# A change to a kernel

A Trainium2 kernel in raw Bass. Each change is traced through the code before it is run; then its result is given, and at the end why.

## The inputs

From the reference program:

~~~python
kernel_name = 'mk_perceiver_d1_seqx_r4_7b0d8c'
~~~

The reference program's inputs, by name, type and shape:

~~~text
x: float32 [32, 32, 256]
ctx_1024: float32 [32, 257, 256]
L0_xattn_Wq: float32 [1024, 256]
L0_xattn_bq: float32 [1024]
L0_xattn_Wk: float32 [1024, 256]
L0_xattn_bk: float32 [1024]
L0_xattn_Wv: float32 [1024, 256]
L0_xattn_bv: float32 [1024]
L0_xattn_Wo: float32 [256, 1024]
L0_xattn_bo: float32 [256]
L0_attn_Wq: float32 [256, 256]
L0_attn_Wk: float32 [256, 256]
L0_attn_Wv: float32 [256, 256]
L0_attn_Wo: float32 [256, 256]
L0_ffn_gate_w: float32 [8, 256]
L0_ffn_w_gate: float32 [8, 256, 352]
L0_ffn_w_up: float32 [8, 256, 352]
L0_ffn_w_down: float32 [8, 352, 256]
L0_ffn_sw_gate: float32 [256, 704]
L0_ffn_sw_up: float32 [256, 704]
L0_ffn_sw_down: float32 [704, 256]
~~~

## The kernel

This version passes the check below. Parts that the changes do not touch are left out, as marked.

~~~python
from contextlib import ExitStack
import numpy as np
import concourse.bass as bass
from concourse import mybir
F32 = mybir.dt.float32
F32R = mybir.dt.float32r
ALU = mybir.AluOpType
ACT = mybir.ActivationFunctionType
AX = mybir.AxisListType
P = 128
D = 256
KC = D // P
B, T = 32, 32
NK = 257
NKP = NK + 1
H, DK = 16, 64
HP = H // 2
LH, LD = 16, 16
LV = LD + 2
GB = 8
NG = B // GB
GR = GB * T
RT = GR // P
ROWS = B * T
TILES = ROWS // P
E, FE = 8, 352
SHARED_TILES = -(-2 * FE // P)
# ... lines 28 to 33 stand in the diff
LN_EPS = 1e-5
EPS = 1e-6
ROUTE_SCALE = 2.5
U_QP, U_ATT, U_O = 0, 16, 20
NU = 21
# ... lines 39 to 41 left out
NEXT = ("xn1", "qb")
LINEAR = ("xn2", "lq", "lk", "v", "sc0", "pv0", "sc1", "pv1", "ot", "y")
FULL = LINEAR + ("xn1", "qb", "xn3", "log", "ct")
LAST = LINEAR + ("xn3", "log", "ct")
WITH_HIGH = ("xn1", "xn2", "lq", "lk", "ot", "xn3")
TAIL = 2 * GB
# ... lines 48 to 55 stand in the diff
    def before(self, u):
        return self.base + self.units.index(u)
    def high(self, u):
        return self.base_high + self.highs.index(u) + 1
    def at(self, slot):
        return [u for u in self.units if SLOT[u] == slot]
def side_of(g):
    if isinstance(g, int):
        assert g == 0
# ... lines 65 to 71 stand in the diff
    def add(self, ins):
        ins.then_inc(self.sem, 1)
        self.n += 1
    def wait(self):
        self.eng.wait_ge(self.sem, self.base + self.n)
# ... lines 77 to 79 left out
def build(nc, a, out):
    ctx = ExitStack()
    with ctx:
        def sem(name):
            return ctx.enter_context(nc.semaphore(name))
        place = {"at": 16512}
        def at(offset, name, shape, dt):
            return nc.alloc_sbuf_tensor_at(name, shape, dt, offset=offset)
        def sb(name, shape, dt):
            offset = place["at"]
            place["at"] = (offset + int(np.prod(shape[1:])) * 4 + 31) // 32 * 32
            return at(offset, name, shape, dt)
        ident = sb("ident", [P, P], F32)
# ... lines 93 to 108 left out
        comb = sb("comb", [P, RT, E], F32)
        PHASE = place["at"]
        bqk = sb("bqk", [H, 1], F32)
        wqb_h = sb("wqb_h", [P, KC, H], F32R)
        wqb_l = sb("wqb_l", [P, KC, H], F32R)
# ... lines 114 to 123 left out
        xg = sb("xg", [P, RT, D], F32)
# ... lines 125 to 127 left out
        vaug = sb("vaug", [P, RT, LH, LV], F32)
# ... lines 129 to 132 left out
        SF = place["at"]
        fm = sb("fm", [P, 2, KC, GR], F32)
        combT = at(SF, "combT", [E, GR], F32)
        qb_sb = at(SF + 1024, "qb_sb", [H, GR], F32)
        SA = place["at"]
        x2s = at(SA, "x2s", [P, 2, KC, GR], F32R)
        am = at(SA, "am", [P, RT, LH, T], F32)
# ... lines 140 to 157 left out
        RA = place["at"]
# ... lines 159 to 167 left out
        RB = RA + 16384
# ... lines 169 to 178 left out
        cl_h = at(RB + 50176, "cl_h", [B, D], F32R)
        cl_l = at(RB + 51200, "cl_l", [B, D], F32R)
        bk_sb = at(RB + 52224, "bk_sb", [P, HP], F32)
        bkd = at(RB + 52288, "bkd", [P, HP, H], F32)
        wqb = at(RB + 52800, "wqb", [P, KC, H], F32)
# ... lines 184 to 206 stand in the diff
        ft_d = nc.dram_tensor("xt_scratch", [NG, P, 2, KC, GR], F32).ap()
        cb_d = nc.dram_tensor("comb_scratch", [E, FE // CB, ROWS], F32).ap()
        def bank3(i, n):
            return ps[:, i, :].rearrange("p (n c) -> p n c", n=n)
        def head(t, h):
            return t[:, :, :, T * h:T * h + T]
        def by_batch(ap):
            return ap.rearrange("p k (b q) -> p k b q", q=T)
        def diag(ap, j):
            flat = ap.rearrange("p a h -> p (a h)")
            return flat[:, j:j + (HP - 1) * (H + 2) + 1:H + 2]
        def groups(eng, body):
# ... lines 219 to 230 stand in the diff
        setup_pe = sem("setup_pe")
        setup_dve = sem("setup_dve")
        whi = sem("weight_high")
# ... lines 234 to 243 left out
        made = sem("unit_made")
        high = sem("unit_high")
        drained = sem("unit_drained")
        side_made = sem("side_unit_made")
        side_high = sem("side_unit_high")
        side_drained = sem("side_unit_drained")
# ... lines 250 to 273 left out
        logit_sub = sem("logits_less_max")
        logit_exp = sem("logits_exp")
        comb_ready = sem("comb_ready")
# ... lines 277 to 283 stand in the diff
        fw_split = sem("ffn_weights_split")
        gu_made = sem("gate_up_made")
        silu_done = sem("silu_done")
        h_mid = sem("h_unweighted_done")
        h_done = sem("h_done")
        h_hi = sem("h_high")
        h_lo = sem("h_low")
        down_done = sem("down_done")
# ... lines 292 to 295 left out
        def f32(ap):
            return ap.bitcast(F32)
        N_CONST = 5
        NUNITS = 2 * FTILES
# ... lines 300 to 309 left out
        LN_LAST = 2 + 3 * (NG - 1)
        block = ctx.enter_context(nc.Block())
        @block.sync
        def _(sp):
# ... lines 314 to 318 left out
            sp.dma_start(xn[:], a["x"][0:GR, :].rearrange("(r p) d -> p r d", p=P)).then_inc(xn_ld, 16)
# ... lines 320 to 326 left out
            sp.dma_start(xg[:], a["x"][0:GR, :].rearrange("(r p) d -> p r d", p=P)).then_inc(xg_ld, 16)
            sp.wait_ge(wlo, 1)
            for j, src in enumerate((cl_h, cl_h, cl_l)):
                sp.dma_start(c3_d[:, j, :], f32(src[:])).then_inc(c3_stored, 16)
            sp.wait_ge(c3_stored, 48)
            with sp.Fori(0, NG) as g:
# ... lines 333 to 337 left out
                for b in range(GB + 1):
# ... lines 339 to 343 left out
                    if b > 0:
                        sp.wait_ge(cn_split, 2 * n)
                        sp.dma_start(cn_raw[:], a["ctx"][bass.ds(n - 1, 1), 0:2 * P, :].rearrange(
                            "o (k p) d -> p (o k) d", p=P)).then_inc(cn_ld, 16)
                        s = (b - 1) % 2
# ... lines 349 to 366 stand in the diff
                    r = j * 2 + s
                    t = r + SHARED_TILES
                    sp.wait_ge(fw_split, 2 * (t - 1))
                    sp.dma_start(fw_raw[s][:], a["ffn"][bass.ds(t, 1)].rearrange("o p w -> p (o w)")
                                 ).then_inc(fw_ld[s], 16)
                    sp.wait_ge(h_done, 2 * (t - 1))
                    for k in range(P // CB):
                        sp.dma_start(cw[s][CB * k:CB * (k + 1), :],
                                     cb_d.rearrange("e r t -> (e r) t")[bass.ds(r * (P // CB) + k, 1), :]
                                     .partition_broadcast(CB).rearrange("p o t -> p (o t)")
                                     ).then_inc(comb_ld[s], 16)
# ... lines 378 to 383 left out
        def _(pool):
            def round_high(dst, src):
                return nc.gpsimd.tensor_tensor(dst, src, zero[:, 0:1].broadcast_to(list(src.shape)), ALU.add)
# ... lines 387 to 390 left out
            st.link(nc.gpsimd.affine_select(out=ident[:], in_=ident[:], compare_op=ALU.not_equal, fill=1.0,
                                            base=0, pattern=[[-1, P]], channel_multiplier=1))
# ... lines 393 to 398 left out
            st.link(nc.gpsimd.affine_select(out=lower[:], in_=lower[:], compare_op=ALU.is_gt, fill=0.0,
                                            base=0, pattern=[[1, E], [-1, E]], channel_multiplier=0))
            for t in (wv_h, wv_l):
                nc.gpsimd.memset(f32(t[:, :, :, DK:2 * DK]), 0.0).then_inc(ct_split, 1)
            nc.gpsimd.memset(vaug[:, :, :, LD:LD + 1], 1.0).then_inc(cn_split, 2)
            nc.gpsimd.memset(vaug[:, :, :, LD + 1:LV], 0.0).then_inc(scores_made, 4)
            nc.gpsimd.memset(combT[:], 0.0).then_inc(u_made, 4)
            nc.gpsimd.memset(rsm[:], 0.0).then_inc(x2_stored, 16)
            nc.gpsimd.memset(rank[:], 0.0).then_inc(x3_stored, 16)
            nc.gpsimd.memset(comb[:], 0.0).then_inc(cb_stored, 16)
# ... lines 409 to 412 left out
            def head_queries(r, g, side):
                pool.wait_ge(f_sum, g + 1)
                if r:
                    pool.wait_ge(side_made, side.count("sc0"))
                nc.gpsimd.tensor_tensor(qx[1][:], fm[:, 0, 1, None, r * P:(r + 1) * P].broadcast_to([P, LH // KC, P]),
                                        of_head[:, :, None].broadcast_to([P, LH // KC, P]), ALU.mult
                                        ).then_inc(f_ready, 1)
            def split_ct(n):
# ... lines 421 to 423 left out
                round_high(flat[0], flat[2]).then_inc(ct_split, 1)
                pool.wait_ge(ct_split, 2 * n + 3)
                nc.gpsimd.tensor_tensor(flat[1], flat[2], f32(flat[0]), ALU.subtract).then_inc(ct_split, 1)
            def split_cn(n):
# ... lines 428 to 430 left out
                round_high(flat[0], flat[2]).then_inc(cn_split, 1)
                pool.wait_ge(cn_split, 2 * n + 3)
                nc.gpsimd.tensor_tensor(flat[1], flat[2], f32(flat[0]), ALU.subtract).then_inc(cn_split, 1)
            root(1)
            def group(g):
# ... lines 436 to 444 left out
                for b in range(GB):
# ... lines 446 to 450 left out
                    if b == 3 and full:
                        head_queries(1, g - 1, side)
                    if b == 5:
                        root(ln + 1)
                    if b == 6 and full:
                        root(ln + 2)
# ... lines 457 to 481 stand in the diff
                return nc.scalar.activation(dst, src, ACT.Identity)
            act.wait_ge(weight_ld[0], 32)
            copy(cl_h[:], cl_raw[:]).then_inc(whi, 1)
            act.wait_ge(const_ld, 16 * N_CONST)
            copy(gate_h[:], gateT[:]).then_inc(whi, 1)
            for i, (hi, raw) in enumerate((
# ... lines 488 to 492 left out
                copy(hi, raw).then_inc(whi, 1)
            act.wait_ge(setup_dve, 4)
            copy(wqb_h[:], wqb[:]).then_inc(whi, 1)
# ... lines 496 to 502 stand in the diff
                    act.wait_ge(side_drained, side.count(u))
                    act.dma_start(qb_d[bass.ds(g, 1)].rearrange("o h r -> (o h) r"), qb_sb[:]
                                  ).then_inc(qb_stored, 16)
                elif u == "xn2":
                    act.wait_ge(x3_stored, 16 * (g + 1))
                    copy(x2s[:, 0], src).then_inc(side_high, 1)
                elif u in ("lq", "lk"):
                    nc.scalar.activation(fa[:, int(u == "lk")], src, ACT.Abs).then_inc(side_high, 1)
# ... lines 511 to 516 left out
                elif u == "ot":
                    copy(ot_h[:], src).then_inc(side_high, 1)
                elif u == "y":
                    act.wait_ge(side_drained, side.count(u))
                    act.dma_start(x2_d[bass.ds(g * GR, GR), :].rearrange("(r p) d -> p r d", p=P), xg[:]
                                  ).then_inc(x2_stored, 16)
# ... lines 523 to 528 stand in the diff
                    act.wait_ge(logit_sub, g + 1)
                    nc.scalar.activation(rl[:], rl[:], ACT.Exp).then_inc(logit_exp, 1)
                elif u == "ct":
                    act.wait_ge(side_drained, side.count(u))
                    act.dma_start(cb_d[:, :, bass.ds(g * GR, GR)],
                                  combT[:, None, :].broadcast_to([E, FE // CB, GR])).then_inc(cb_stored, 16)
            side_unit(FIRST_SIDE, "xn1", 0)
            side_unit(FIRST_SIDE, "qb", 0)
            def group(g):
                side = side_of(g)
                def high_part(u, dst, src, bias=None):
                    act.wait_ge(made, g * NU + u + 1)
# ... lines 541 to 544 left out
                if len(side.units) > 2:
                    act.wait_ge(made, g * NU)
# ... lines 547 to 564 left out
                def slot(k):
                    for u in side.at(k):
                        side_unit(side, u, g + 1 if u in NEXT else g - 1)
                    if k == 9:
                        if len(side.units) > 2:
                            act.wait_ge(side_made, side.count("ot"))
                        act.dma_start(xn[:], a["x"][bass.ds((g + 1) * GR, GR), :].rearrange(
                            "(r p) d -> p r d", p=P)).then_inc(xn_ld, 16)
                    if k == 15 and len(side.units) > 2:
                        act.wait_ge(x2_stored, 16 * (g + 1))
# ... lines 575 to 582 left out
                for b in range(GB):
                    for k in range(2):
                        act.wait_ge(pt_made, g * (3 * GB) + 3 * b + k + 1)
                        copy(pt_h[:, k, :], ps[:, 4 + k, :]).then_inc(pt_hi, 1)
                    act.wait_ge(pt_made, g * (3 * GB) + 3 * b + 3)
                    copy(pl3[:], ps[0:3, UB, :]).then_inc(pt_hi, 1)
# ... lines 589 to 591 left out
                    for dt in range(KC):
                        act.wait_ge(u_made, g * (2 * GB) + 4 + 2 * b + dt + 1)
                        copy(qu_h[:, dt, b, :], ps[:, UB, :]).then_inc(u_hi, 1)
# ... lines 595 to 597 left out
                for i in range(4):
                    high_part(U_ATT + i, [at_h[:, 2 * i + k, :] for k in range(2)],
                              [bank3(ATT_BANK[i], 2)[:, k, :] for k in range(2)],
                              [bv_sb[:, 2 * i + k:2 * i + k + 1] for k in range(2)])
# ... lines 602 to 622 stand in the diff
        @block.vector
        def _(dve):
            V = nc.vector
# ... lines 626 to 634 left out
            def row_stats(steps, x):
                for r in range(RT):
                    steps.add(V.bn_stats(stats[:, r, :], x[:, r, :]))
                steps.wait()
                steps.add(V.memset(lnt[:, 3, :], 0.0))
                for r in range(RT):
                    steps.add(V.bn_aggr(mv[:, r, :], stats[:, r, :]))
                steps.wait()
                V.tensor_scalar(lnt[:, 0, :], mv[:, :, 1], LN_EPS, None, ALU.add).then_inc(ln_var, 1)
            def normalize_rows(steps, n, x):
                dve.wait_ge(ln_y, n)
                steps.link(V.tensor_tensor(lnt[:, 3, :], lnt[:, 2, :], lnt[:, 2, :], ALU.mult))
                steps.link(V.tensor_tensor(lnt[:, 3, :], lnt[:, 3, :], lnt[:, 0, :], ALU.mult))
                steps.link(V.tensor_scalar(lnt[:, 3, :], lnt[:, 3, :], -0.5, 1.5, ALU.mult, ALU.add))
                steps.link(V.tensor_tensor(lnt[:, 3, :], lnt[:, 2, :], lnt[:, 3, :], ALU.mult))
                for r in range(RT):
                    V.tensor_scalar(xn[:, r, :], x[:, r, :], mv[:, r, 0:1], lnt[:, 3, r:r + 1],
                                    ALU.subtract, ALU.mult).then_inc(xn_ready, 1)
            def features(g):
                dve.wait_ge(f_ln, g + 1)
                fl = [t[:].rearrange("p j k r -> p (j k r)") for t in (fm, fa)]
                V.scalar_tensor_tensor(fl[0], fl[0], EPS, fl[1], ALU.add, ALU.add).then_inc(f_sum, 1)
                dve.wait_ge(f_sum, g + 1)
            def head_queries(r):
                V.tensor_tensor(qx[0][:], fm[:, 0, 0, None, r * P:(r + 1) * P].broadcast_to([P, LH // KC, P]),
# ... lines 660 to 666 stand in the diff
                    dve.wait_ge(side_made, side.count(u))
                if u in ("xn1", "xn2", "xn3", "ot"):
# ... lines 669 to 675 stand in the diff
                        dve.wait_ge(cb_stored, 16 * (g + 1))
                        dve.wait_ge(qb_stored, 16 * (g + 2))
                    V.tensor_scalar(fm[:, int(u == "lk")], src, 0.0, None, ALU.max).then_inc(side_drained, 1)
                elif u == "v":
# ... lines 680 to 691 stand in the diff
                                    den[:, 1, r, :, None].broadcast_to([P, LH, LD]), ALU.mult
                                    ).then_inc(side_drained, 1)
                elif u == "y":
                    V.tensor_tensor(xg[:], src, xg[:], ALU.add).then_inc(side_drained, 1)
# ... lines 696 to 706 stand in the diff
                V.tensor_copy(rsm[:, 3, :], rsm[:, 0, :]).then_inc(logit_sub, 1)
            def route(steps, g):
                dve.wait_ge(logit_exp, g + 1)
                steps.link(V.tensor_reduce(rsm[:, 1, :], rl[:], AX.X, ALU.add))
                steps.link(V.reciprocal(rsm[:, 1, :], rsm[:, 1, :]))
                steps.link(V.tensor_tensor(rl[:], rl[:], wide(rsm[:, 1, :]), ALU.mult))
                of_e = rl[:, :, :, None].broadcast_to([P, RT, E, E])
                of_f = rl[:, :, None, :].broadcast_to([P, RT, E, E])
                steps.add(V.tensor_tensor(rgt[:], of_f, of_e, ALU.is_gt))
                steps.link(V.tensor_tensor(req[:], of_f, of_e, ALU.is_equal))
                steps.link(V.tensor_tensor(req[:], req[:], lower[:, None].broadcast_to([P, RT, E, E]), ALU.mult))
                steps.link(V.tensor_tensor(rgt[:], rgt[:], req[:], ALU.add))
                steps.link(V.tensor_reduce(rank[:], rgt[:], AX.X, ALU.add))
                steps.link(V.tensor_scalar(rank[:], rank[:], 1.5, None, ALU.is_lt))
                steps.link(V.tensor_tensor(rl[:], rl[:], rank[:], ALU.mult))
                steps.link(V.tensor_reduce(rsm[:, 2, :], rl[:], AX.X, ALU.add))
                steps.link(V.tensor_scalar(rsm[:, 2, :], rsm[:, 2, :], 1e-20, None, ALU.add))
                steps.link(V.reciprocal(rsm[:, 2, :], rsm[:, 2, :]))
                steps.link(V.tensor_scalar(rsm[:, 2, :], rsm[:, 2, :], ROUTE_SCALE, None, ALU.mult))
                V.tensor_tensor(comb[:], rl[:], wide(rsm[:, 2, :]), ALU.mult).then_inc(comb_ready, 1)
# ... lines 727 to 732 left out
            V.tensor_tensor(cl_l[:], cl_raw[:], f32(cl_h[:]), ALU.subtract).then_inc(wlo, 1)
            dve.wait_ge(whi, 2)
            V.tensor_tensor(gate_l[:], gateT[:], f32(gate_h[:]), ALU.subtract).then_inc(wlo, 1)
# ... lines 736 to 739 left out
            for i, (lo_, raw, hi) in enumerate((
# ... lines 741 to 746 left out
                V.tensor_tensor(lo_, raw, f32(hi), ALU.subtract).then_inc(wlo, 1)
            side_unit(first, FIRST_SIDE, "xn1", 0)
            side_unit(first, FIRST_SIDE, "qb", 0)
            def group(g):
# ... lines 751 to 757 left out
                def low_part(u, dst, src, hi, bias=None):
                    dve.wait_ge(high, g * N_HIGH + HIGH_OF[u])
                    for k in range(len(dst)):
                        if bias is None:
                            ins = V.tensor_tensor(dst[k], src[k], f32(hi[k]), ALU.subtract)
                        else:
                            ins = V.scalar_tensor_tensor(dst[k], src[k], bias[k], f32(hi[k]), ALU.add, ALU.subtract)
# ... lines 765 to 772 left out
                for i in range(QU):
                    dve.wait_ge(q_high, g * QU + i + 1)
                    for k in range(2):
                        hp = 2 * i + k
                        ins = V.scalar_tensor_tensor(q_l[:, hp, :], bank3(i, 2)[:, k, :], bq_sb[:, hp:hp + 1],
# ... lines 778 to 810 left out
                for b in range(GB):
# ... lines 812 to 827 left out
                    elif full:
                        dve.wait_ge(side_made, side.count("xn1"))
                        normalize_rows(steps, ln + 2, xg)
                    for dt in range(KC):
                        dve.wait_ge(u_hi, g * (2 * GB) + 2 * b + dt + 1)
                        V.tensor_tensor(qu_l[:, dt, b, :], ps[:, UB, :], f32(qu_h[:, dt, b, :]),
                                        ALU.subtract).then_inc(u_lo, 1)
# ... lines 835 to 851 left out
                dve.wait_ge(made, g * NU + U_O + 1)
                V.tensor_tensor(xg[:], bank3(O_BANK, RT), xg[:], ALU.add).then_inc(drained, 1)
                dve.wait_ge(drained, g * NU + U_O + 1)
                assert steps.n == (DVE_G if full else DVE_0), (full, steps.n)
            dve.wait_ge(c3_stored, 48)
            groups(dve, group)
# ... lines 858 to 899 stand in the diff
            dve.wait_ge(fx_ld, 16)
            for r in range(TILES):
                if r % 2 == 0:
                    dve.wait_ge(fy_made, r // 2 + 1)
                V.tensor_tensor(fy[:, r, :], ps[:, 4 + r // 2, (r % 2) * D:(r % 2 + 1) * D], fx[:, r, :],
                                ALU.add).then_inc(fy_ready, 1)
        @block.tensor
        def _(pe):
            mm = nc.tensor.matmul
            def mm3(dst, w, x, start, stop):
                mm(dst, w[0], x[0], start=start, stop=False)
                mm(dst, w[0], x[1], start=False, stop=False)
                return mm(dst, w[1], x[0], start=False, stop=stop)
# ... lines 913 to 935 left out
            def side_waits(side, u, g, ln):
                if u != side.units[0] or side is not FIRST_SIDE:
                    pe.wait_ge(side_drained, side.before(u))
                if u in ("xn1", "xn2", "xn3"):
                    pe.wait_ge(xn_ready, RT * ln)
                elif u in ("sc0", "sc1"):
                    pe.wait_ge(f_ready, 4 * g + 2 * int(u[2]) + 2)
# ... lines 943 to 955 stand in the diff
                elif u == "v":
                    for r in range(RT):
                        w = slice(r * P, (r + 1) * P)
                        for kc in range(KC):
                            ins = mm3(bank[:, r * D:(r + 1) * D], (x2s[:, 0, kc, w], x2s[:, 1, kc, w]),
                                      (lw_h[:, 2, kc, :], lw_l[:, 2, kc, :]), kc == 0, kc == 1)
                elif u in ("sc0", "sc1"):
                    r = int(u[2])
# ... lines 964 to 977 stand in the diff
                elif u == "y":
                    for r in range(RT):
                        w = slice(r * P, (r + 1) * P)
                        for kc in range(KC):
                            ins = mm3(bank[:, r * D:(r + 1) * D], (ot_h[:, kc, w], ot_l[:, kc, w]),
                                      (lw_h[:, 3, kc, :], lw_l[:, 3, kc, :]), kc == 0, kc == 1)
                elif u == "log":
                    for r in range(RT):
                        w = slice(r * P, (r + 1) * P)
                        for kc in range(KC):
                            ins = mm3(bank[:, r * E:(r + 1) * E], (x2s[:, 0, kc, w], x2s[:, 1, kc, w]),
# ... lines 989 to 995 stand in the diff
            pe.wait_ge(wlo, 9)
            pe.wait_ge(setup_dve, 5)
            side_waits(FIRST_SIDE, "qb", 0, 1)
            side_unit(FIRST_SIDE, "qb")
            pe.wait_ge(side_drained, 2)
# ... lines 1001 to 1011 left out
            def group(g):
# ... lines 1013 to 1025 left out
                for h in range(H):
                    if full and h == 1:
                        pe.wait_ge(drained, g * NU)
                    if full and h == 3:
                        pe.wait_ge(side_drained, side.base)
                    if h >= 4:
                        pe.wait_ge(drained, g * NU + U_QP + h - 3)
                    pe.wait_ge(q_drained, g * QU + h // 4 + 1)
                    rows = slice(DK * (h % 2), DK * (h % 2) + DK)
# ... lines 1035 to 1039 left out
                    ins.then_inc(made, 1)
# ... lines 1041 to 1077 left out
                for b in range(GB):
# ... lines 1079 to 1087 left out
                    for dt in range(KC):
                        units = side.at(2 * b + dt)
                        def waits():
                            for u in units:
                                side_waits(side, u, g + 1 if u in NEXT else g - 1, lns.get(u))
# ... lines 1093 to 1104 left out
                for i in range(4):
                    if i == 3:
                        pe.wait_ge(drained, g * NU + U_ATT + 1)
# ... lines 1108 to 1115 left out
                    ins.then_inc(made, 1)
# ... lines 1117 to 1120 left out
                pe.wait_ge(drained, g * NU + U_ATT + 4)
                for r in range(RT):
                    w = slice(r * P, (r + 1) * P)
                    for hp in range(HP):
                        ins = mm3(ps[:, O_BANK, r * D:(r + 1) * D], (at_h[:, hp, w], at_l[:, hp, w]),
                                  (wo_h[:, hp, :], wo_l[:, hp, :]), hp == 0, hp == HP - 1)
# ... lines 1127 to 1164 stand in the diff
                    ins = nc.tensor.transpose(ps[:, 4 + r // 2, (r % 2) * D + dt * P:(r % 2) * D + (dt + 1) * P],
                                              fo[:, dt, r * P:(r + 1) * P], ident[:])
                if r % 2:
                    ins.then_inc(fy_made, 1)
def kernel(**inputs):
# ... lines 1170 to 1179 left out
    def tiles(gate, up, down):
# ... lines 1181 to 1186 left out
        rows = _np.zeros((128 * n, 256), down.dtype)
# ... lines 1188 to 1221 left out
~~~

## The check

Each version is built for the chip and then run in the instruction-level simulator with its race detector on. The run must end, and the outputs must be finite and agree with the reference within bounds. A version can fail by a data race, a semaphore race, a deadlock, NaN or inf, wrong values, a read of memory that it has not written, or a refusal by the build. The simulator fills memory that was never written with NaN and refuses most reads of bytes that still belong to an earlier tile. The race detector takes semaphore waits and drains, with what follows from them, as order. Queue order serves between TensorE's matmuls and transposes, except in the row-tile case below; on another engine it does not order a compute instruction's write after an earlier compute instruction's read, whatever the distance. It also counts as data races, when nothing orders them, two engines on one PSUM bank and 32-partition quadrant, reads included; two matmuls from different row tiles of one tiling mode into one bank and quadrant; and two Pool instructions in which different Q7 cores both read or both write the same 16 partitions, the cores being counted from each operand's start partition. A wait on an engine's compute instruction covers its earlier compute instructions. Most reads of SBUF or PSUM bytes last written under another tensor's name are refused, padding included.

## Change 1, to the kernel above

~~~diff
--- before.py
+++ after.py
@@ -28,6 +28,7 @@
 ROUTED_TILES = E * FE // P
 FTILES = SHARED_TILES + ROUTED_TILES
 FW = 2 * KC * P + D
+EARLY = 5
 CB = 32
 HALF = 512
 SCALE = 1.0 / 8.0
@@ -48,8 +49,8 @@
 SLOT = {"xn2": 0, "lq": 1, "lk": 2, "v": 3, "sc0": 5, "pv0": 6, "sc1": 7, "pv1": 8, "ot": 9, "y": 10,
         "xn1": 12, "qb": 13, "xn3": 14, "log": 15, "ct": TAIL}
 class Side:
-    def __init__(self, units, base, base_high):
-        self.units, self.base, self.base_high = units, base, base_high
+    def __init__(self, units, base, base_high, bank=7):
+        self.units, self.base, self.base_high, self.bank = units, base, base_high, bank
         self.highs = [u for u in units if u in WITH_HIGH]
     def count(self, u):
         return self.base + self.units.index(u) + 1
@@ -65,7 +66,11 @@
         return Side(NEXT, len(NEXT), 1)
     return Side(FULL, (g - 1) * len(FULL) + 2 * len(NEXT), (g - 1) * 6 + 2)
 FIRST_SIDE = Side(NEXT, 0, 0)
-LAST_SIDE = Side(LAST, (NG - 1) * len(FULL) + 2 * len(NEXT), (NG - 1) * 6 + 2)
+LAST_SIDE = Side(LAST, (NG - 1) * len(FULL) + 2 * len(NEXT), (NG - 1) * 6 + 2, bank=1)
+def ffn_unit(u):
+    return (u % EARLY, u // EARLY) if u < 2 * EARLY else (u // 2, u % 2)
+def ffn_slot(t):
+    return t if t < EARLY else t % 2
 class Steps:
     def __init__(self, eng, sem, base=0):
         self.eng, self.sem, self.base, self.n = eng, sem, base, 0
@@ -184,23 +189,25 @@
         gateT = at(RB + 52928, "gateT", [P, KC, E], F32)
         assert END <= nc.sbuf_usable_end, (END, nc.sbuf_usable_end)
         place["at"] = RA
-        fts = sb("fts", [P, 2, KC, ROWS], F32R)
-        fw_raw = [sb(f"fw_raw{s}", [P, FW], F32) for s in range(2)]
-        fw_h = [sb(f"fw_h{s}", [P, FW], F32R) for s in range(2)]
-        fw_l = [sb(f"fw_l{s}", [P, FW], F32R) for s in range(2)]
-        cw = [sb(f"comb_rows{s}", [P, ROWS], F32) for s in range(2)]
-        assert place["at"] <= nc.sbuf_usable_end, place["at"]
-        place["at"] = PHASE
-        fx = sb("fx", [P, TILES, D], F32)
         sg = [sb(f"sg{s}", [P, HALF], F32) for s in range(2)]
         hm = [sb(f"hm{s}", [P, HALF], F32) for s in range(2)]
         hh = [sb(f"hh{s}", [P, HALF], F32R) for s in range(2)]
         hl = [sb(f"hl{s}", [P, HALF], F32R) for s in range(2)]
+        assert place["at"] <= RB, place["at"]
+        place["at"] = RB
+        fts = sb("fts", [P, 2, KC, ROWS], F32R)
+        fw_raw = [sb(f"fw_raw{s}", [P, FW], F32) for s in range(2)]
+        cw = [sb(f"comb_rows{s}", [P, ROWS], F32) for s in range(2)]
+        fw_h = [sb(f"fw_h{s}", [P, FW], F32R) for s in range(EARLY)]
+        fw_l = [sb(f"fw_l{s}", [P, FW], F32R) for s in range(EARLY)]
+        assert place["at"] <= nc.sbuf_usable_end, place["at"]
+        place["at"] = PHASE
+        fx = sb("fx", [P, TILES, D], F32)
         fo = sb("fo", [P, KC, ROWS], F32)
         fy = sb("fy", [P, TILES, D], F32)
         assert place["at"] <= SA, place["at"]
         ps = ctx.enter_context(nc.psum_tensor("ps", [P, 8, 512], F32))
-        UB, SIDE = 6, 7
+        UB = 6
         c3_d = nc.dram_tensor("c3_scratch", [B, 3, D], F32).ap()
         qb_d = nc.dram_tensor("qb_scratch", [NG + 1, H, GR], F32).ap()
         x2_d = nc.dram_tensor("x2_scratch", [ROWS, D], F32).ap()
@@ -219,12 +226,11 @@
             body(0)
             with eng.Fori(1, NG) as g:
                 body(g)
-        def for_tiles(eng, tile):
-            for t in range(SHARED_TILES):
-                tile(t, t % 2)
+        def for_routed(eng, unit):
             with eng.Fori(0, ROUTED_TILES // 2) as j:
                 for s in range(2):
-                    tile(j * 2 + SHARED_TILES + s, s)
+                    for half in range(2):
+                        unit(j * 4 + 2 * SHARED_TILES + 2 * s + half, half, half, s, j)
         const_ld = sem("const_loaded")
         weight_ld = [sem(f"weight_loaded{i}") for i in range(6)]
         mask_ready = sem("mask_ready")
@@ -277,7 +283,7 @@
         x2_stored = sem("x2_stored")
         x3_stored = sem("xt_stored")
         cb_stored = sem("comb_stored")
-        ft_ld = sem("ffn_xT_loaded")
+        ft_ld = [sem(f"ffn_xT_loaded{h}") for h in range(2)]
         fx_ld = sem("ffn_x_loaded")
         comb_ld = [sem(f"comb_loaded{s}") for s in range(2)]
         fw_ld = [sem(f"ffn_weights_loaded{s}") for s in range(2)]
@@ -349,18 +355,19 @@
                         sp.wait_ge(u_made, 2 * n)
                         sp.dma_start(f32(c3[s][:]), c3_d[bass.ds(n - 1, 1)].rearrange("o j d -> (o j) d")
                                      ).then_inc(c3_ld[s], 16)
-            sp.wait_ge(drained, NG * NU)
+            sp.wait_ge(made, (NG - 1) * NU + U_O)
             for t in range(2):
                 sp.dma_start(fw_raw[t][:], a["ffn"][t]).then_inc(fw_ld[t], 16)
-            for g in range(NG):
+            for g in range(NG - 1):
                 sp.wait_ge(x3_stored, 16 * (g + 2))
                 for k in range(2):
-                    sp.dma_start(f32(fts[:, k, :, g * GR:(g + 1) * GR]), ft_d[g, :, k]).then_inc(ft_ld, 16)
-            sp.wait_ge(x2_stored, 16 * (NG + 1))
-            sp.dma_start(fx[:], x2_d.rearrange("(r p) d -> p r d", p=P)).then_inc(fx_ld, 16)
+                    sp.dma_start(f32(fts[:, k, :, g * GR:(g + 1) * GR]), ft_d[g, :, k]
+                                 ).then_inc(ft_ld[g // (NG // 2)], 16)
             for t in range(2, SHARED_TILES):
                 sp.wait_ge(fw_split, 2 * (t - 1))
                 sp.dma_start(fw_raw[t % 2][:], a["ffn"][t]).then_inc(fw_ld[t % 2], 16)
+            sp.wait_ge(x2_stored, 16 * (NG + 1))
+            sp.dma_start(fx[:], x2_d.rearrange("(r p) d -> p r d", p=P)).then_inc(fx_ld, 16)
             sp.wait_ge(cb_stored, 16 * (NG + 1))
             with sp.Fori(0, ROUTED_TILES // 2) as j:
                 for s in range(2):
@@ -457,25 +464,28 @@
                     if b + 1 < GB:
                         split_cn(n + 1)
             groups(pool, group)
+            def split(t, s, raw, turn):
+                pool.wait_ge(fw_ld[raw], 16 * turn)
+                if not isinstance(t, int):
+                    pool.wait_ge(down_done, 2 * (t - 1))
+                round_high(fw_h[s][:], fw_raw[raw][:]).then_inc(fw_split, 1)
+                pool.wait_ge(fw_split, 2 * t + 1)
+                nc.gpsimd.tensor_tensor(fw_l[s][:], fw_raw[raw][:], f32(fw_h[s][:]), ALU.subtract
+                                        ).then_inc(fw_split, 1)
+            split(0, 0, 0, 1)
             root(LN_LAST + 1)
-            def split(t, s, turn):
-                pool.wait_ge(fw_ld[s], 16 * turn)
-                if not isinstance(t, int) or t >= 2:
-                    pool.wait_ge(down_done, 2 * (t - 1))
-                round_high(fw_h[s][:], fw_raw[s][:]).then_inc(fw_split, 1)
-                pool.wait_ge(fw_split, 2 * t + 1)
-                nc.gpsimd.tensor_tensor(fw_l[s][:], fw_raw[s][:], f32(fw_h[s][:]), ALU.subtract
-                                        ).then_inc(fw_split, 1)
+            split(1, 1, 1, 1)
+            split(2, 2, 0, 2)
             head_queries(0, NG - 1, LAST_SIDE)
             head_queries(1, NG - 1, LAST_SIDE)
-            split(0, 0, 1)
+            split(3, 3, 1, 2)
+            split(4, 4, 0, 3)
             root(LN_LAST + 2)
-            split(1, 1, 1)
-            for t in range(2, SHARED_TILES):
-                split(t, t % 2, t // 2 + 1)
+            pool.wait_ge(down_done, EARLY + 2)
+            split(5, ffn_slot(5), 1, 3)
             with pool.Fori(0, ROUTED_TILES // 2) as j:
                 for s in range(2):
-                    split(j * 2 + SHARED_TILES + s, s, j + SHARED_TILES // 2 + 1)
+                    split(j * 2 + SHARED_TILES + s, s, s, j + SHARED_TILES // 2 + 1)
         @block.scalar
         def _(act):
             def copy(dst, src):
@@ -496,7 +506,7 @@
             def side_unit(side, u, g):
                 if u in WITH_HIGH:
                     act.wait_ge(side_made, side.count(u))
-                src = bank3(SIDE, KC)
+                src = bank3(side.bank, KC)
                 if u == "xn1":
                     copy(x1_h[:], src).then_inc(side_high, 1)
                 elif u == "qb":
@@ -523,6 +533,9 @@
                 elif u == "xn3":
                     copy(x2s[:, 0], src).then_inc(side_high, 1)
                     act.wait_ge(side_drained, side.count(u))
+                    if side is LAST_SIDE:
+                        act.dma_start(f32(fts[:, :, :, (NG - 1) * GR:]), f32(x2s[:])).then_inc(ft_ld[1], 16)
+                        return
                     act.dma_start(ft_d[bass.ds(g, 1)].rearrange("o p k c r -> p (o k c) r"),
                                   f32(x2s[:].rearrange("p k c r -> p (k c) r"))).then_inc(x3_stored, 16)
                 elif u == "log":
@@ -602,21 +615,47 @@
                 slot(TAIL)
             act.wait_ge(c3_stored, 48)
             groups(act, group)
-            for u in LAST:
+            def last_side(u):
                 side_unit(LAST_SIDE, u, NG - 1)
-            def unit(i, half):
+            def silu(i, p):
                 act.wait_ge(gu_made, 2 * i + 1)
                 if not isinstance(i, int) or i >= 2:
                     act.wait_ge(h_done, i - 1)
-                nc.scalar.activation(sg[half][:], ps[:, 4 + 2 * half, :], ACT.Silu).then_inc(silu_done, 1)
+                nc.scalar.activation(sg[p][:], ps[:, 4 + 2 * p, :], ACT.Silu).then_inc(silu_done, 1)
+            def hidden_high(i, p):
                 act.wait_ge(h_done, i + 1)
                 if not isinstance(i, int) or i >= 2:
                     act.wait_ge(down_done, i - 1)
-                copy(hh[half][:], hm[half][:]).then_inc(h_hi, 1)
-            def ffn_tile(t, s):
-                for half in range(2):
-                    unit(2 * t + half, half)
-            for_tiles(act, ffn_tile)
+                copy(hh[p][:], hm[p][:]).then_inc(h_hi, 1)
+            act.wait_ge(made, NG * NU)
+            silu(0, 0)
+            last_side("xn2")
+            hidden_high(0, 0)
+            silu(1, 1)
+            hidden_high(1, 1)
+            last_side("lq")
+            last_side("lk")
+            last_side("v")
+            silu(2, 0)
+            hidden_high(2, 0)
+            silu(3, 1)
+            last_side("ot")
+            hidden_high(3, 1)
+            last_side("y")
+            silu(4, 0)
+            last_side("xn3")
+            hidden_high(4, 0)
+            last_side("log")
+            silu(5, 1)
+            hidden_high(5, 1)
+            last_side("ct")
+            for u in range(6, 2 * SHARED_TILES):
+                silu(u, u % 2)
+                hidden_high(u, u % 2)
+            def unit(i, half, p, s, j):
+                silu(i, p)
+                hidden_high(i, p)
+            for_routed(act, unit)
             act.wait_ge(down_done, NUNITS)
             for r in (0, 2):
                 copy(fo[:, r // 2, 0:HALF], ps[:, r, :]).then_inc(fo_ready, 1)
@@ -660,7 +699,7 @@
                                 of_head[:, :, None].broadcast_to([P, LH // KC, P]), ALU.mult
                                 ).then_inc(f_ready, 1)
             def side_unit(steps, side, u, g):
-                src = bank3(SIDE, KC)
+                src = bank3(side.bank, KC)
                 if u in WITH_HIGH:
                     dve.wait_ge(side_high, side.high(u))
                 else:
@@ -669,7 +708,7 @@
                     hi, lo = {"xn1": (x1_h[:], x1_l[:]), "ot": (ot_h[:], ot_l[:])}.get(u, (x2s[:, 0], x2s[:, 1]))
                     V.tensor_tensor(lo, src, f32(hi), ALU.subtract).then_inc(side_drained, 1)
                 elif u == "qb":
-                    V.tensor_scalar(qb_sb[:], ps[0:H, SIDE, 0:GR], bqk[:, 0:1], None, ALU.add
+                    V.tensor_scalar(qb_sb[:], ps[0:H, side.bank, 0:GR], bqk[:, 0:1], None, ALU.add
                                     ).then_inc(side_drained, 1)
                 elif u in ("lq", "lk"):
                     if u == "lq":
@@ -680,12 +719,12 @@
                     V.tensor_copy(vaug[:, :, :, 0:LD], src.rearrange("p r (h e) -> p r h e", e=LD)
                                   ).then_inc(side_drained, 1)
                 elif u in ("sc0", "sc1"):
-                    V.tensor_tensor(am[:, int(u[2])], ps[:, SIDE, :].rearrange("p (h t) -> p h t", t=T),
+                    V.tensor_tensor(am[:, int(u[2])], ps[:, side.bank, :].rearrange("p (h t) -> p h t", t=T),
                                     causal[:, None, :].broadcast_to([P, LH, T]), ALU.mult
                                     ).then_inc(side_drained, 1)
                 elif u in ("pv0", "pv1"):
                     r = int(u[2])
-                    nd = ps[:, SIDE, 0:LH * LV].rearrange("p (h e) -> p h e", e=LV)
+                    nd = ps[:, side.bank, 0:LH * LV].rearrange("p (h e) -> p h e", e=LV)
                     steps.link(V.tensor_scalar(den[:, 0, r, :], nd[:, :, LD], EPS, None, ALU.add))
                     steps.link(V.reciprocal(den[:, 1, r, :], den[:, 0, r, :]))
                     V.tensor_tensor(xn[:, r, :].rearrange("p (h e) -> p h e", e=LD), nd[:, :, 0:LD],
@@ -696,11 +735,11 @@
                 elif u == "log":
                     logits(steps, side)
                 elif u == "ct":
-                    V.tensor_copy(combT[:], ps[0:E, SIDE, 0:GR]).then_inc(side_drained, 1)
+                    V.tensor_copy(combT[:], ps[0:E, side.bank, 0:GR]).then_inc(side_drained, 1)
             def wide(ap):
                 return ap[:, :, None].broadcast_to([P, RT, E])
             def logits(steps, side):
-                lg = ps[:, SIDE, 0:RT * E].rearrange("p (t e) -> p t e", e=E)
+                lg = ps[:, side.bank, 0:RT * E].rearrange("p (t e) -> p t e", e=E)
                 steps.link(V.tensor_reduce(rsm[:, 0, :], lg, AX.X, ALU.max))
                 V.tensor_tensor(rl[:], lg, wide(rsm[:, 0, :]), ALU.subtract).then_inc(side_drained, 1)
                 dve.wait_ge(side_drained, side.count("log"))
@@ -858,42 +897,64 @@
             last = Steps(dve, dve_steps, DVE_FIRST + DVE_0 + (NG - 1) * DVE_G)
             row_stats(last, xg)
             normalize_rows(last, LN_LAST + 1, xg)
-            for u in LAST:
+            def last_side(u):
                 side_unit(last, LAST_SIDE, u, NG - 1)
-                if u == "v":
-                    features(NG - 1)
-                    head_queries(0)
-                if u == "pv0":
-                    head_queries(1)
-                if u == "log":
-                    route(last, NG - 1)
-                if u == "y":
-                    dve.wait_ge(side_drained, LAST_SIDE.count("y"))
-                    row_stats(last, xg)
-                    normalize_rows(last, LN_LAST + 2, xg)
-            def unit(i, half, s, routed):
+            def hidden(i, p, comb_row=None):
                 dve.wait_ge(gu_made, 2 * i + 2)
                 dve.wait_ge(silu_done, i + 1)
                 if not isinstance(i, int) or i >= 2:
                     dve.wait_ge(h_hi, i - 1)
-                up = ps[:, 5 + 2 * half, :]
-                if not routed:
-                    V.tensor_tensor(hm[half][:], up, sg[half][:], ALU.mult).then_inc(h_done, 1)
+                up = ps[:, 5 + 2 * p, :]
+                if comb_row is None:
+                    V.tensor_tensor(hm[p][:], up, sg[p][:], ALU.mult).then_inc(h_done, 1)
                 else:
-                    V.tensor_tensor(sg[half][:], up, sg[half][:], ALU.mult).then_inc(h_mid, 1)
+                    V.tensor_tensor(sg[p][:], up, sg[p][:], ALU.mult).then_inc(h_mid, 1)
                     dve.wait_ge(h_mid, i - 2 * SHARED_TILES + 1)
-                    V.tensor_tensor(hm[half][:], sg[half][:], cw[s][:, half * HALF:(half + 1) * HALF], ALU.mult
-                                    ).then_inc(h_done, 1)
+                    V.tensor_tensor(hm[p][:], sg[p][:], comb_row, ALU.mult).then_inc(h_done, 1)
+            def hidden_low(i, p):
                 dve.wait_ge(h_hi, i + 1)
-                V.tensor_tensor(hl[half][:], hm[half][:], f32(hh[half][:]), ALU.subtract).then_inc(h_lo, 1)
-            def ffn_tile(t, s):
-                routed = not isinstance(t, int)
-                if routed:
-                    turn = (t - SHARED_TILES - s) * 32 + 64
-                    dve.wait_ge(comb_ld[s], turn)
-                for half in range(2):
-                    unit(t * 2 + half, half, s, routed)
-            for_tiles(dve, ffn_tile)
+                V.tensor_tensor(hl[p][:], hm[p][:], f32(hh[p][:]), ALU.subtract).then_inc(h_lo, 1)
+            hidden(0, 0)
+            last_side("xn2")
+            hidden_low(0, 0)
+            hidden(1, 1)
+            hidden_low(1, 1)
+            last_side("lq")
+            last_side("lk")
+            last_side("v")
+            features(NG - 1)
+            head_queries(0)
+            hidden(2, 0)
+            hidden_low(2, 0)
+            last_side("sc0")
+            head_queries(1)
+            last_side("pv0")
+            last_side("sc1")
+            last_side("pv1")
+            hidden(3, 1)
+            last_side("ot")
+            hidden_low(3, 1)
+            last_side("y")
+            dve.wait_ge(side_drained, LAST_SIDE.count("y"))
+            row_stats(last, xg)
+            normalize_rows(last, LN_LAST + 2, xg)
+            hidden(4, 0)
+            last_side("xn3")
+            hidden_low(4, 0)
+            last_side("log")
+            route(last, NG - 1)
+            hidden(5, 1)
+            hidden_low(5, 1)
+            last_side("ct")
+            for u in range(6, 2 * SHARED_TILES):
+                hidden(u, u % 2)
+                hidden_low(u, u % 2)
+            def unit(i, half, p, s, j):
+                if half == 0:
+                    dve.wait_ge(comb_ld[s], (P // CB) * 16 * (j + 1))
+                hidden(i, p, cw[s][:, half * HALF:(half + 1) * HALF])
+                hidden_low(i, p)
+            for_routed(dve, unit)
             dve.wait_ge(down_done, NUNITS)
             for r in (1, 3):
                 V.tensor_copy(fo[:, r // 2, HALF:ROWS], ps[:, r, :]).then_inc(fo_ready, 1)
@@ -943,13 +1004,13 @@
                 elif u == "ct":
                     pe.wait_ge(comb_ready, g + 1)
             def side_unit(side, u):
-                bank = ps[:, SIDE, :]
+                bank = ps[:, side.bank, :]
                 if u in ("xn1", "xn2", "xn3"):
                     ins = transposes(bank)
                 elif u == "qb":
                     for kc in range(KC):
                         x = [t[:, kc, :].rearrange("p (b q) -> p q b", q=T) for t in (x1_h, x1_l)]
-                        ins = mm3(ps[0:H, SIDE, 0:GR], (wqb_h[:, kc, :], wqb_l[:, kc, :]), x, kc == 0, kc == 1)
+                        ins = mm3(ps[0:H, side.bank, 0:GR], (wqb_h[:, kc, :], wqb_l[:, kc, :]), x, kc == 0, kc == 1)
                 elif u in ("lq", "lk"):
                     for et in range(KC):
                         ins = projection(bank[:, et * GR:(et + 1) * GR], int(u == "lk"), et)
@@ -964,14 +1025,14 @@
                     for et in range(KC):
                         for b4 in range(4):
                             w = slice(r * P + T * b4, r * P + T * b4 + T)
-                            ins = mm(ps[T * b4:T * b4 + T, SIDE, et * GR:(et + 1) * GR], fm[:, 1, et, w],
+                            ins = mm(ps[T * b4:T * b4 + T, side.bank, et * GR:(et + 1) * GR], fm[:, 1, et, w],
                                      qx[et][:, :, T * b4:T * b4 + T], start=True, stop=True)
                 elif u in ("pv0", "pv1"):
                     r = int(u[2])
                     for b4 in range(4):
                         rows = slice(T * b4, T * b4 + T)
                         for h in range(LH):
-                            ins = mm(ps[rows, SIDE, h * LV:(h + 1) * LV], am[rows, r, h, :], vaug[rows, r, h, :],
+                            ins = mm(ps[rows, side.bank, h * LV:(h + 1) * LV], am[rows, r, h, :], vaug[rows, r, h, :],
                                      start=True, stop=True)
                 elif u == "ot":
                     ins = transposes(bank)
@@ -989,7 +1050,7 @@
                                       (gate_h[:, kc, :], gate_l[:, kc, :]), kc == 0, kc == 1)
                 elif u == "ct":
                     for r in range(RT):
-                        ins = nc.tensor.transpose(ps[0:E, SIDE, r * P:(r + 1) * P], comb[:, r, :], ident[:])
+                        ins = nc.tensor.transpose(ps[0:E, side.bank, r * P:(r + 1) * P], comb[:, r, :], ident[:])
                 ins.then_inc(side_made, 1)
             side_waits(FIRST_SIDE, "xn1", 0, 1)
             side_unit(FIRST_SIDE, "xn1")
@@ -1127,38 +1188,79 @@
                 ins.then_inc(made, 1)
                 queries(3)
             groups(pe, group)
-            for u in LAST:
+            def last_side(u):
                 side_waits(LAST_SIDE, u, NG - 1, {"xn2": LN_LAST + 1, "xn3": LN_LAST + 2}.get(u))
                 side_unit(LAST_SIDE, u)
-            pe.wait_ge(side_drained, LAST_SIDE.base + len(LAST))
-            pe.wait_ge(ft_ld, 32 * NG)
-            def down(i, half, s, start=False, stop=False):
+            def gate_up(i, half, p, s):
+                if not isinstance(i, int) or i >= 2:
+                    pe.wait_ge(h_lo, i - 1)
+                tok = slice(half * HALF, (half + 1) * HALF)
+                for gu in range(2):
+                    if isinstance(i, int) and i == 0 and gu == 1:
+                        pe.wait_ge(drained, NG * NU)
+                    for kc in range(KC):
+                        w = slice((gu * KC + kc) * P, (gu * KC + kc + 1) * P)
+                        ins = mm3(ps[:, 4 + 2 * p + gu, :], (fw_h[s][:, w], fw_l[s][:, w]),
+                                  (fts[:, 0, kc, tok], fts[:, 1, kc, tok]), kc == 0, kc == 1)
+                    ins.then_inc(gu_made, 1)
+            def down(i, half, p, s, start=False, stop=False):
                 pe.wait_ge(h_lo, i + 1)
                 for dt in range(KC):
                     w = slice(2 * KC * P + dt * P, 2 * KC * P + (dt + 1) * P)
                     ps_ = ps[:, 2 * dt + half, :]
-                    mm(ps_, fw_h[s][:, w], hh[half][:], start=start, stop=False, skip_group_check=True)
-                    mm(ps_, fw_h[s][:, w], hl[half][:], start=False, stop=False, skip_group_check=True)
-                    ins = mm(ps_, fw_l[s][:, w], hh[half][:], start=False, stop=stop, skip_group_check=True)
+                    mm(ps_, fw_h[s][:, w], hh[p][:], start=start, stop=False, skip_group_check=True)
+                    mm(ps_, fw_h[s][:, w], hl[p][:], start=False, stop=False, skip_group_check=True)
+                    ins = mm(ps_, fw_l[s][:, w], hh[p][:], start=False, stop=stop, skip_group_check=True)
                 ins.then_inc(down_done, 1)
-            def unit(i, half, s):
-                if not isinstance(i, int) or i >= 2:
-                    pe.wait_ge(h_lo, i - 1)
-                for gu in range(2):
-                    for kc in range(KC):
-                        w = slice((gu * KC + kc) * P, (gu * KC + kc + 1) * P)
-                        tok = slice(half * HALF, (half + 1) * HALF)
-                        ins = mm3(ps[:, 4 + 2 * half + gu, :], (fw_h[s][:, w], fw_l[s][:, w]),
-                                  (fts[:, 0, kc, tok], fts[:, 1, kc, tok]), kc == 0, kc == 1)
-                    ins.then_inc(gu_made, 1)
-                if not isinstance(i, int) or i >= 1:
-                    down(i - 1, 1 - half, s if half else 1 - s, start=isinstance(i, int) and i <= 2)
-            def ffn_tile(t, s):
+            def first_gate_up(u):
+                t, half = ffn_unit(u)
                 pe.wait_ge(fw_split, 2 * t + 2)
-                for half in range(2):
-                    unit(t * 2 + half, half, s)
-            for_tiles(pe, ffn_tile)
-            down(NUNITS - 1, 1, (FTILES - 1) % 2, stop=True)
+                gate_up(u, half, u % 2, ffn_slot(t))
+            def first_down(u):
+                t, half = ffn_unit(u)
+                down(u, half, u % 2, ffn_slot(t), start=t == 0)
+            pe.wait_ge(ft_ld[0], 32 * (NG // 2))
+            first_gate_up(0)
+            last_side("xn2")
+            first_gate_up(1)
+            first_down(0)
+            last_side("lq")
+            last_side("lk")
+            first_down(1)
+            last_side("v")
+            first_gate_up(2)
+            last_side("sc0")
+            first_down(2)
+            last_side("pv0")
+            last_side("sc1")
+            last_side("pv1")
+            first_gate_up(3)
+            last_side("ot")
+            first_down(3)
+            last_side("y")
+            first_gate_up(4)
+            last_side("xn3")
+            first_down(4)
+            last_side("log")
+            pe.wait_ge(ft_ld[1], 32 * (NG // 2 - 1) + 16)
+            first_gate_up(5)
+            first_gate_up(6)
+            last_side("ct")
+            pe.wait_ge(side_drained, LAST_SIDE.base + len(LAST))
+            first_down(5)
+            for u in range(7, 2 * SHARED_TILES):
+                first_gate_up(u)
+                first_down(u - 1)
+            def unit(i, half, p, s, j):
+                if half == 0:
+                    pe.wait_ge(fw_split, i + 2)
+                gate_up(i, half, p, s)
+                if half:
+                    down(i - 1, 0, 0, s)
+                else:
+                    down(i - 1, 1, 1, 1 - s)
+            for_routed(pe, unit)
+            down(NUNITS - 1, 1, 1, (FTILES - 1) % 2, stop=True)
             pe.wait_ge(fo_ready, 4)
             for r in range(TILES):
                 for dt in range(KC):
~~~

### Trace

1. The hunks in order.
- `EARLY = 5`. `Side` gains a `bank` (7 by default, 1 for LAST_SIDE). `ffn_unit` and `ffn_slot` are new.
- Layout: sg/hm/hh/hl move to RA; fts, fw_raw, cw, five fw_h and five fw_l move to RB; fx stays at PHASE and fo, fy follow it.
- `for_routed` replaces `for_tiles`, and ft_ld becomes two semaphores.
- SP starts on `made` 83, loads fts for g = 0..2 only, and loads fx after the shared weights.
- Pool's splits are spread through the tail. ACT and DVE interleave FFN units 0..5 with the last side, PE also the gate/up of unit 6. ACT copies the last x2s straight into fts.

2. Constants. SHARED_TILES = ceil(704/128) = 6, ROUTED_TILES = 22, FTILES = 28, NUNITS = 56, NG = 4. Units 0..4 are tiles 0..4 with half 0, units 5..9 are tiles 0..4 with half 1, and units 10 and 11 are tile 5. Each of the 12 pairs occurs once.

3. Accumulators. `ps_ = ps[:, 2 * dt + half, :]`: half 0 uses banks 0 and 2, half 1 uses banks 1 and 3. Does the last side in bank 1 destroy a partial sum? Downs 0..4 are all half 0. The first half-1 down is unit 5, after `pe.wait_ge(side_drained, LAST_SIDE.base + len(LAST))`. `start=t == 0` is true for units 0 and 5 only, one start per bank. The Trainium skill's PSUM page says a `first_mm` clears only the bank it writes, so side matmuls in bank 1 leave banks 0 and 2 alone.

4. Gate/up banks are 4,5 (p=0) and 6,7 (p=1). Unit 0 writes bank 4 before `drained` 84 is awaited and bank 5 after it. All ATT units are drained by `pe.wait_ge(drained, g * NU + U_ATT + 4)`, so the only open reader in banks 4 and 5 is DVE on O_BANK, if that is one of them. O_BANK's value is left out; the placement of the wait at `gu == 1` fits 5. Units with p=1 use bank 7, the group's side bank; `last_side("xn2")` comes first and waits for `side.before(u)`, all earlier sides drained. UB (6) was drained before the ATT units used qu. For i>=2, `h_lo >= i-1` means hidden_low(i-2), hence its silu and its hidden product, have finished.

5. SBUF WAR inside the FFN. sg[p]: silu(i) waits h_done i-1. hm[p]: hidden(i) writes what hidden_low(i-2) read on the same DVE queue; `gu_made 2i+2` follows PE's `h_lo i-1`, which orders it. hh[p] waits down_done i-1, and hl[p] follows through `h_hi i+1`. All closed, unit 2 and unit 13 alike.

6. RA region: sg, hm, hh, hl take 4×4096 = 16384 bytes, exactly RB-RA. The likely old owners are at_h and at_l, read by the O matmuls. ACT waits `made, NG * NU` before silu(0), and DVE writes hm only after silu_done. PE writes neither. Closed.

7. RB region: fts 16384, fw_raw 6144, cw 8192, fw_h 15360, fw_l 15360, total 61440. The RB base and END are left out, so the total against `nc.sbuf_usable_end` cannot be formed; the printed gateT already reaches RB+52992. Is `made` 83 enough for SP's first writes? It covers every PE instruction through ATT 3. Afterwards come, among others, ACT/DVE evacuation of ATT 3, the side's ct, queries(2), O, and queries(3). Their operands' homes are left out. The old wait on `drained` 84 did not cover queries(3) either, while it covered the O reads; whether wo_h sits in RB is not printed. RB's printed members are setup values (cl_h, bkd, gateT). No conflict is shown.

8. fts data. ft_ld[0] gets 4 DMAs = 64, and PE waits 32*2 = 64. ft_ld[1] gets two for g=2 (32) plus ACT's 16 = 48; PE waits 32+16 = 48, the full sum, so no partial completion can stand in for another. Half 0 reads columns 0..511, from g = 0 and 1. Columns 768..1023 come from x2s after `side_drained` of xn3, covering ACT's high and DVE's low. No later unit writes x2s or am. x3_stored reaches 16+48 = 64; SP waits 32, 48, 64, and ACT's xn2 waits 64. Nothing printed waits for 80.

9. Weights. split(t) waits `fw_split 2t+1` for its low half. SP reloads raw for t=2 at fw_split 2, t=5 at 8. Turns: raw 0 takes 1,2,3 (t=0,2,4), raw 1 takes 1,2,3 (t=1,3,5); routed begins at j+4 = 4. Slot 1 is reused by t=5 after down_done 7, whose last unit is 6 = tile 1 half 1. Slot 0 by t=6 after 10, covering unit 5 and tile 0. t=7 waits 12, the end of tile 5. PE's routed wait for i=12 is 14 = 2*6+2. First routed down is unit 11 from slot 1-s = 1. The last uses slot 27%2 = 1. comb_ld: 4*16*(j+1), the old number.

10. Deadlock check along PE: gu0 needs, besides the g = 0 and 1 fts loads and `drained` 84, only split(0), placed before Pool's root. xn2 needs root(LN_LAST+1), which needs DVE row_stats, already issued. d0 needs hh0, behind ACT's xn2, which PE issued. lq's drain follows DVE hl1, needing gu1, silu1 and hh1, all ahead. gu2 needs split(2), before Pool's head_queries; DVE issues features and head_queries(0) before hidden(2), and f_ln comes from ACT before silu(2). Pool's head_queries(1) needs sc0 made, issued after gu2. gu3 needs split(3), after it.

11. Next stretch: silu3 precedes ACT's ot, and gu3 precedes PE's ot; hl3 waits hh3, behind ot. y precedes row_stats and root(LN_LAST+2), behind split(4), which needs no down. gu4, xn3, d4 match silu4, xn3, hh4. gu5 waits ft_ld[1], from ACT's xn3, which waits the DVE drain behind hidden(4) and silu4. gu6 needs h_lo 5 = hl4. ct needs comb_ready from route, before hidden(5). split(5) needs down_done 7, given by d6 after gu7; gu10 is the first use of tile 5. No cycle.

12. fx load. SP now waits only for x2_stored 80 and no longer for the last xn3 store, so it can run beside DVE's row_stats/normalize reads of xg. fx covers PHASE to PHASE+8192. Before xg stand bqk, wqb_h, wqb_l (288 bytes) plus ten left-out lines. The old assertion required SA-PHASE >= 40960, while the printed xg, vaug and fm are only about 8.4 KB of it, so large weights lie in the gap; xg being past 8192 is plausible but not proven. y and lq/lk/v are complete by that store, and the log operands were already exposed to fx in the old order.

13. Weighing. Printed counts, banks and orders all close. The remaining risks are hidden placements: xg against fx, wo_h against RB, O_BANK, and the space limit. The riskiest new access is the last side's use of bank 1 beside open accumulators, closed by the wait on `LAST_SIDE.base + len(LAST)` ahead of `first_down(5)`. The forecast is a pass.

Verdict before the run: it passes the check (chance of passing: 77 in 100).

### Result

The version passed the check.

## Why change 1 passed

A near version failed with a semaphore race:

~~~text
SemaphoreRace: PE (I-5756) waits for semaphore $158 ffn_xT_loaded >= 64, which can be met by SP (I-415) (incremented it to 16), SP (I-416) (incremented it to 32), SP (I-418) (incremented it to 48), SP (I-419) (incremented it to 64) and also by SP (I-418) (incremented it to 48), SP (I-419) (incremented it to 64), SP (I-421) (incremented it to 80), SP (I-422) (incremented it to 96): on hardware the wait may pass after either.
~~~

From that version to this one:

~~~diff
--- before.py
+++ after.py
@@ -284,5 +284,5 @@
         x3_stored = sem("xt_stored")
         cb_stored = sem("comb_stored")
-        ft_ld = sem("ffn_xT_loaded")
+        ft_ld = [sem(f"ffn_xT_loaded{h}") for h in range(2)]
         fx_ld = sem("ffn_x_loaded")
         comb_ld = [sem(f"comb_loaded{s}") for s in range(2)]
@@ -362,5 +362,6 @@
                 sp.wait_ge(x3_stored, 16 * (g + 2))
                 for k in range(2):
-                    sp.dma_start(f32(fts[:, k, :, g * GR:(g + 1) * GR]), ft_d[g, :, k]).then_inc(ft_ld, 16)
+                    sp.dma_start(f32(fts[:, k, :, g * GR:(g + 1) * GR]), ft_d[g, :, k]
+                                 ).then_inc(ft_ld[g // (NG // 2)], 16)
             for t in range(2, SHARED_TILES):
                 sp.wait_ge(fw_split, 2 * (t - 1))
@@ -534,5 +535,5 @@
                     act.wait_ge(side_drained, side.count(u))
                     if side is LAST_SIDE:
-                        act.dma_start(f32(fts[:, :, :, (NG - 1) * GR:]), f32(x2s[:])).then_inc(ft_ld, 16)
+                        act.dma_start(f32(fts[:, :, :, (NG - 1) * GR:]), f32(x2s[:])).then_inc(ft_ld[1], 16)
                         return
                     act.dma_start(ft_d[bass.ds(g, 1)].rearrange("o p k c r -> p (o k c) r"),
@@ -1219,5 +1220,5 @@
                 t, half = ffn_unit(u)
                 down(u, half, u % 2, ffn_slot(t), start=t == 0)
-            pe.wait_ge(ft_ld, 64)
+            pe.wait_ge(ft_ld[0], 32 * (NG // 2))
             first_gate_up(0)
             last_side("xn2")
@@ -1242,5 +1243,5 @@
             first_down(4)
             last_side("log")
-            pe.wait_ge(ft_ld, 32 * (NG - 1) + 16)
+            pe.wait_ge(ft_ld[1], 32 * (NG // 2 - 1) + 16)
             first_gate_up(5)
             first_gate_up(6)
~~~

The likeliest break is PE reading `fts` before its columns have landed. `first_gate_up(0)` needs columns 0 to 511, which the g = 0 and g = 1 loads fill; g = 2 and the last group fill the others.

This version splits the semaphore. `ft_ld[g // (NG // 2)]` gives `ft_ld[0]` four DMAs, 64 in all, and PE waits `32 * (NG // 2)` = 64. `ft_ld[1]` gets two SP DMAs plus ACT's one, 48, and PE waits `32 * (NG // 2 - 1) + 16` = 48. Each wait asks for everything its semaphore ever receives, so only one set of DMAs can meet it.

The near version put all of them on one `ft_ld` and waited for 64. Its message says SP I-415, I-416, I-418 and I-419 could meet that wait, and so could I-418 and I-419 with I-421 and I-422. The last two are likely the g = 2 loads, with the first pair unfinished.

The rule is in the message and in the Trainium skill's page on DMA. DMAs in flight complete in no fixed order, and when they share a semaphore, early engine completions of a later one can fill the count. That page supports harm on a chip for the near version; a chip run is not run.

The trace in hindsight. Step 8 decided it: it counted 64 against 64 and 48 against 48, "the full sum, so no partial completion can stand in for another", which is the near version's fault closed. Step 13 ranked bank 1 as the riskiest access instead; step 3 closed that soundly.

Steps 4, 6, 7 and 12 leaned on left-out lines: O_BANK's number, the old owners of RA, the place of `wo_h`, the space total, and `xg` against `fx`. The pass settles that the build had room and that the checker met no conflict in those places; it settles nothing about a chip.

To carry over. When a wait on a semaphore shared by several DMAs is moved earlier so that it asks for less than the total, check whether DMAs outside the wanted set can already be in flight without being ordered after the increments that the wait counts. If they can, either each waited set needs its own semaphore and a wait for its full sum, or the wait must count those DMAs too, or those DMAs must be ordered after the wait or after the counted increments.
